# Four table lookups in the opening block, and the odd tile's feature turn and first MLP layer moved into the end of its own block

A Trainium2 kernel in raw Bass, reviewed for correctness before it was run.

## The reference

~~~python
import numpy as np
import jax
import jax.numpy as jnp
def _softmax(x, axis=-1):
    return jax.nn.softmax(x, axis=axis)
def _gelu(x):
    return jax.nn.gelu(x, approximate=True)
def _silu(x):
    return jax.nn.silu(x)
def _sigmoid(x):
    return jax.nn.sigmoid(x)
def _layernorm(x, axis=-1, eps=1e-05):
    m = jnp.mean(x, axis=axis, keepdims=True)
    v = jnp.var(x, axis=axis, keepdims=True)
    return (x - m) / jnp.sqrt(v + eps)
def _scatter_add(tgt, idx, src, axis=0):
    return tgt.at[idx].add(src)
def _segment_sum(src, seg, n):
    return jax.ops.segment_sum(src, seg, n)
kernel_name = 'mk_dlrm_tower_d1_rec_r8_51883a'
def setup_inputs(seed: int=0):
    np.random.seed(seed)
    _w = jnp.asarray
    def _rec_inputs():
        import jax
        import jax.numpy as jnp
        _tk = jax.random.key(seed)
        ids = jnp.stack([jax.random.randint(jax.random.fold_in(_tk, 200 + f), (2048,), 0, v, jnp.int32) for f, v in enumerate([1000, 12500, 125000, 1000, 1250, 12500, 1250, 1000, 12500, 1000, 1250, 1250, 1000, 1000, 1000, 1000, 12500, 1000, 1000, 12500, 1000, 12500, 12500, 1000, 1000, 1250])], axis=1)
        tbl_0 = 0.05 * jax.random.normal(jax.random.fold_in(_tk, 500 + 0), (1000, 128), jnp.float32)
        tbl_1 = 0.05 * jax.random.normal(jax.random.fold_in(_tk, 500 + 1), (12500, 128), jnp.float32)
        tbl_2 = 0.05 * jax.random.normal(jax.random.fold_in(_tk, 500 + 2), (125000, 128), jnp.float32)
        tbl_3 = 0.05 * jax.random.normal(jax.random.fold_in(_tk, 500 + 3), (1000, 128), jnp.float32)
        tbl_4 = 0.05 * jax.random.normal(jax.random.fold_in(_tk, 500 + 4), (1250, 128), jnp.float32)
        tbl_5 = 0.05 * jax.random.normal(jax.random.fold_in(_tk, 500 + 5), (12500, 128), jnp.float32)
        tbl_6 = 0.05 * jax.random.normal(jax.random.fold_in(_tk, 500 + 6), (1250, 128), jnp.float32)
        tbl_7 = 0.05 * jax.random.normal(jax.random.fold_in(_tk, 500 + 7), (1000, 128), jnp.float32)
        tbl_8 = 0.05 * jax.random.normal(jax.random.fold_in(_tk, 500 + 8), (12500, 128), jnp.float32)
        tbl_9 = 0.05 * jax.random.normal(jax.random.fold_in(_tk, 500 + 9), (1000, 128), jnp.float32)
        tbl_10 = 0.05 * jax.random.normal(jax.random.fold_in(_tk, 500 + 10), (1250, 128), jnp.float32)
        tbl_11 = 0.05 * jax.random.normal(jax.random.fold_in(_tk, 500 + 11), (1250, 128), jnp.float32)
        tbl_12 = 0.05 * jax.random.normal(jax.random.fold_in(_tk, 500 + 12), (1000, 128), jnp.float32)
        tbl_13 = 0.05 * jax.random.normal(jax.random.fold_in(_tk, 500 + 13), (1000, 128), jnp.float32)
        tbl_14 = 0.05 * jax.random.normal(jax.random.fold_in(_tk, 500 + 14), (1000, 128), jnp.float32)
        tbl_15 = 0.05 * jax.random.normal(jax.random.fold_in(_tk, 500 + 15), (1000, 128), jnp.float32)
        tbl_16 = 0.05 * jax.random.normal(jax.random.fold_in(_tk, 500 + 16), (12500, 128), jnp.float32)
        tbl_17 = 0.05 * jax.random.normal(jax.random.fold_in(_tk, 500 + 17), (1000, 128), jnp.float32)
        tbl_18 = 0.05 * jax.random.normal(jax.random.fold_in(_tk, 500 + 18), (1000, 128), jnp.float32)
        tbl_19 = 0.05 * jax.random.normal(jax.random.fold_in(_tk, 500 + 19), (12500, 128), jnp.float32)
        tbl_20 = 0.05 * jax.random.normal(jax.random.fold_in(_tk, 500 + 20), (1000, 128), jnp.float32)
        tbl_21 = 0.05 * jax.random.normal(jax.random.fold_in(_tk, 500 + 21), (12500, 128), jnp.float32)
        tbl_22 = 0.05 * jax.random.normal(jax.random.fold_in(_tk, 500 + 22), (12500, 128), jnp.float32)
        tbl_23 = 0.05 * jax.random.normal(jax.random.fold_in(_tk, 500 + 23), (1000, 128), jnp.float32)
        tbl_24 = 0.05 * jax.random.normal(jax.random.fold_in(_tk, 500 + 24), (1000, 128), jnp.float32)
        tbl_25 = 0.05 * jax.random.normal(jax.random.fold_in(_tk, 500 + 25), (1250, 128), jnp.float32)
        _rk = jax.random.fold_in(_tk, 7)
        r_dense_features = -0.000520686 + 1.00062 * jax.random.normal(jax.random.fold_in(_rk, 101), (2048, 128), jnp.float32)
        W_top1 = 0.0405887 * jax.random.normal(jax.random.fold_in(_tk, 801), (607, 512), jnp.float32)
        W_top2 = 0.0441942 * jax.random.normal(jax.random.fold_in(_tk, 802), (512, 256), jnp.float32)
        W_top3 = 0.0625 * jax.random.normal(jax.random.fold_in(_tk, 803), (256, 1), jnp.float32)
        b_top1 = jnp.zeros((512,), jnp.float32)
        b_top2 = jnp.zeros((256,), jnp.float32)
        return (r_dense_features, ids, tbl_0, tbl_1, tbl_2, tbl_3, tbl_4, tbl_5, tbl_6, tbl_7, tbl_8, tbl_9, tbl_10, tbl_11, tbl_12, tbl_13, tbl_14, tbl_15, tbl_16, tbl_17, tbl_18, tbl_19, tbl_20, tbl_21, tbl_22, tbl_23, tbl_24, tbl_25, W_top1, b_top1, W_top2, b_top2, W_top3)
    r_dense_features, ids, tbl_0, tbl_1, tbl_2, tbl_3, tbl_4, tbl_5, tbl_6, tbl_7, tbl_8, tbl_9, tbl_10, tbl_11, tbl_12, tbl_13, tbl_14, tbl_15, tbl_16, tbl_17, tbl_18, tbl_19, tbl_20, tbl_21, tbl_22, tbl_23, tbl_24, tbl_25, W_top1, b_top1, W_top2, b_top2, W_top3 = _rec_inputs()
    def _L0_rec_setup():
        import jax, jax.numpy as jnp
        import numpy as np
        B, F, D = (2048, 26, 128)
        key = jax.random.key(seed)
        k1, k2 = jax.random.split(key)
        dense_features = jax.random.normal(k1, (B, D), dtype=jnp.float32)
        sparse_values = jax.random.normal(k2, (B, F, D), dtype=jnp.float32)
        return {'dense_features': dense_features, 'sparse_values': sparse_values}
    _L0_rec_all = _L0_rec_setup()
    _L0_rec_in = {k: v for k, v in _L0_rec_all.items() if k in ()}
    del _L0_rec_all
    return {'r_dense_features': r_dense_features, 'ids': ids, 'tbl_0': tbl_0, 'tbl_1': tbl_1, 'tbl_2': tbl_2, 'tbl_3': tbl_3, 'tbl_4': tbl_4, 'tbl_5': tbl_5, 'tbl_6': tbl_6, 'tbl_7': tbl_7, 'tbl_8': tbl_8, 'tbl_9': tbl_9, 'tbl_10': tbl_10, 'tbl_11': tbl_11, 'tbl_12': tbl_12, 'tbl_13': tbl_13, 'tbl_14': tbl_14, 'tbl_15': tbl_15, 'tbl_16': tbl_16, 'tbl_17': tbl_17, 'tbl_18': tbl_18, 'tbl_19': tbl_19, 'tbl_20': tbl_20, 'tbl_21': tbl_21, 'tbl_22': tbl_22, 'tbl_23': tbl_23, 'tbl_24': tbl_24, 'tbl_25': tbl_25, 'W_top1': W_top1, 'b_top1': b_top1, 'W_top2': W_top2, 'b_top2': b_top2, 'W_top3': W_top3}
def reference(r_dense_features, ids, tbl_0, tbl_1, tbl_2, tbl_3, tbl_4, tbl_5, tbl_6, tbl_7, tbl_8, tbl_9, tbl_10, tbl_11, tbl_12, tbl_13, tbl_14, tbl_15, tbl_16, tbl_17, tbl_18, tbl_19, tbl_20, tbl_21, tbl_22, tbl_23, tbl_24, tbl_25, W_top1, b_top1, W_top2, b_top2, W_top3):
    import jax
    import jax.numpy as jnp
    def _L0_rec_ref(dense_features, sparse_values):
        import jax, jax.numpy as jnp
        import numpy as np
        B, F, D = (2048, 26, 128)
        sd = jnp.einsum('bfd,bd->bf', sparse_values, dense_features)
        ss = jnp.einsum('bfd,bgd->bfg', sparse_values, sparse_values)
        iu, ju = jnp.triu_indices(F, k=1)
        pairs = ss[:, iu, ju]
        return jnp.concatenate([dense_features, sd, pairs], axis=1)
    e = jnp.stack([tbl_0[ids[:, 0]], tbl_1[ids[:, 1]], tbl_2[ids[:, 2]], tbl_3[ids[:, 3]], tbl_4[ids[:, 4]], tbl_5[ids[:, 5]], tbl_6[ids[:, 6]], tbl_7[ids[:, 7]], tbl_8[ids[:, 8]], tbl_9[ids[:, 9]], tbl_10[ids[:, 10]], tbl_11[ids[:, 11]], tbl_12[ids[:, 12]], tbl_13[ids[:, 13]], tbl_14[ids[:, 14]], tbl_15[ids[:, 15]], tbl_16[ids[:, 16]], tbl_17[ids[:, 17]], tbl_18[ids[:, 18]], tbl_19[ids[:, 19]], tbl_20[ids[:, 20]], tbl_21[ids[:, 21]], tbl_22[ids[:, 22]], tbl_23[ids[:, 23]], tbl_24[ids[:, 24]], tbl_25[ids[:, 25]]], axis=1)
    z = _L0_rec_ref(r_dense_features, e)
    z = z.reshape(z.shape[0], -1)
    h = jnp.concatenate([z, r_dense_features], axis=1)
    h = jnp.maximum(h @ W_top1 + b_top1, 0.0)
    h = jnp.maximum(h @ W_top2 + b_top2, 0.0)
    y = h @ W_top3
    return y
_drawn_inputs = setup_inputs
def setup_inputs(seed=0):
    import zlib
    import numpy as np
    out = dict(_drawn_inputs(seed))
    spreads = {'b_top1': (0.0, 0.1), 'b_top2': (0.0, 0.1)}
    factors = {}
    for name, (base, spread) in spreads.items():
        noise = np.random.default_rng([zlib.crc32(name.encode()), seed]).standard_normal(out[name].shape)
        drawn = base * np.exp(spread * noise) if base else spread * noise
        out[name] = jnp.asarray(drawn.astype(out[name].dtype))
    for name, factor in factors.items():
        out[name] = (out[name] * factor).astype(out[name].dtype)
    return out
~~~

## The kernel before

This version passed the check below.

~~~python
import concourse.bass as bass
from concourse import mybir
from contextlib import ExitStack
def dlrm_tower_kernel(nc, dense, ids, tables, W_top1, b_top1, W_top2, b_top2, W_top3, y):
    fp32 = mybir.dt.float32
    fp32r = mybir.dt.float32r
    fp16 = mybir.dt.float16
    int32 = mybir.dt.int32
    ALU = mybir.AluOpType
    ACT = mybir.ActivationFunctionType
    P = 128
    B, D = dense.shape
    F = len(tables)
    ITEMS = F + 1
    N1, N2 = W_top1.shape[1], W_top2.shape[1]
    N = B // P
    T = 2
    S = N // T
    BS = T * P
    BANK = 512
    GS = 4
    SLOT = P // GS
    GT = P // GS
    FG = 4
    GFILLS = GT // FG
    ACT_QUADRANTS = 3
    MATMUL_TABLES = (12, 13, 14, 15, 17, 18, 20, 23)[:5]
    L = len(MATMUL_TABLES)
    L0 = 2
    PAIRED = 2
    LP = -(-L // PAIRED)
    assert L0 == PAIRED and LP == 3
    V = tables[MATMUL_TABLES[0]].shape[0]
    VC = -(-V // P)
    VP = V // VC
    assert VC * VP == V and V <= 2048 and all(tables[f].shape[0] == V for f in MATMUL_TABLES)
    QUAD = 4
    gathered = [f for f in range(F) if f not in MATMUL_TABLES]
    turned_items = gathered + [F]
    QUADS = -(-len(turned_items) // QUAD)
    TF = T * QUADS
    quad = [turned_items[QUAD * k:QUAD * k + QUAD] for k in range(QUADS)]
    extra = list(MATMUL_TABLES[L0:])
    quad += [extra[k:k + QUAD] for k in range(0, len(extra), QUAD)]
    QUADS0 = len(quad)
    TF0 = T * QUADS0
    assert TF % 2 == 0 and TF0 % 2 == 0
    TURN_AFTER = (0, 1, 3, 4)
    place = gathered + extra
    def runs(items):
        out = []
        for j, f in enumerate(items):
            if out and out[-1][1] + out[-1][2] == f:
                out[-1][2] += 1
            else:
                out.append([j, f, 1])
        return out
    PAIRS = F * (F - 1) // 2
    Z = F + PAIRS
    ZC = 3
    ZK = Z // ZC
    assert ZC * ZK == Z and ZK <= P
    pair_at = [F + f * (F - 1) - f * (f - 1) // 2 for f in range(F)]
    M1, M2 = N1 // P, N2 // P
    def fills_before(s):
        return 0 if isinstance(s, int) and s == 0 else TF * s + TF0 - TF
    def lookups_before(s):
        return 0 if isinstance(s, int) and s == 0 else L * s + L0 - L
    def pairs_before(s):
        return 0 if isinstance(s, int) and s == 0 else LP * s + 1 - LP
    def in_pair(q):
        return min(PAIRED, L - PAIRED * q)
    ctx = ExitStack()
    with ctx:
        def sb(name, shape, dt=fp32):
            return ctx.enter_context(nc.sbuf_tensor(name, shape, dt))
        def pb(name, shape):
            return ctx.enter_context(nc.psum_tensor(name, shape, fp32))
        def sem(name):
            return ctx.enter_context(nc.semaphore(name))
        ids_sb = sb("ids_sb", [P, T, F], int32)
        ids_mm = sb("ids_mm", [P, T, F], int32)
        ids16 = sb("ids16", [P, T, F], fp16)
        rows = [sb(f"rows{j}", [P, len(place), D]) for j in range(2)]
        dense_sb = sb("dense_sb", [P, T, D])
        eT = sb("eT", [P, T, GT, GS, SLOT])
        dT = sb("dT", [P, BS])
        table_hi = sb("table_hi", [VP, L, VC, D], fp32r)
        table_lo = sb("table_lo", [VP, L, VC, D], fp32r)
        row_of = sb("row_of", [VP, VC])
        onehot = [sb(f"onehot{q}", [VP, VC, in_pair(q), BS], fp32r) for q in range(LP)]
        gram_sb = [sb(f"gram_sb{j}", [P, ITEMS, GT]) for j in range(2)]
        gram_i = sb("gram_i", [P, ITEMS, SLOT])
        feats = [sb(f"feats{j}", [P, Z]) for j in range(2)]
        featsT = sb("featsT", [ZK, ZC, P])
        h1T = sb("h1T", [P, M1, P])
        h2T = sb("h2T", [P, M2, P])
        y_sb = sb("y_sb", [P, N])
        w1 = sb("w1", [ZK, ZC, N1])
        w1s = sb("w1s", [P, N1])
        w2 = sb("w2", [P, M1, N2])
        w3 = sb("w3", [P, M2])
        b1 = sb("b1", [P, M1])
        b2 = sb("b2", [P, M2])
        ident = sb("ident", [P, P])
        ident16 = sb("ident16", [P, P], fp16)
        RAW = 2
        raw_table = sb("raw_table", [VP, RAW, VC, D])
        w1d = sb("w1d", [P, 2, N1])
        tp = [pb(f"tp{j}", [P, QUAD, P]) for j in range(2)]
        gm = [pb(f"gm{j}", [P, FG, P]) for j in range(2)]
        mx = [pb(f"mx{j}", [P, BANK]) for j in range(2)]
        idb = [pb(f"idb{j}", [P, PAIRED, BS]) for j in range(2)]
        ids_in = [sem(f"ids_in{t}") for t in range(T)]
        ids_mm_in = sem("ids_mm_in")
        dense_in = [sem(f"dense_in{t}") for t in range(T)]
        table_in = [sem(f"table_in{j}") for j in range(RAW)]
        w1_in = sem("w1_in")
        w1d_in = sem("w1d_in")
        tail_in = sem("tail_in")
        y_out = sem("y_out")
        rows_in = [[sem(f"rows_in{j}_{k}") for k in range(QUADS0)] for j in range(2)]
        pool_steps = sem("pool_steps")
        ident_zero = sem("ident_zero")
        ident_ok = sem("ident_ok")
        row_of_ok = sem("row_of_ok")
        ident16_ok = sem("ident16_ok")
        slots_zero = sem("slots_zero")
        w1s_ok = sem("w1s_ok")
        hi_ok = sem("hi_ok")
        lo_ok = sem("lo_ok")
        ids16_ok = sem("ids16_ok")
        ids_spread = sem("ids_spread")
        onehot_ok = sem("onehot_ok")
        looked_up = sem("looked_up")
        looked_copied = sem("looked_copied")
        turned = sem("turned")
        turned_copied = sem("turned_copied")
        gram_done = sem("gram_done")
        gram_copied = sem("gram_copied")
        gram_copied_act = sem("gram_copied_act")
        gram_turned = sem("gram_turned")
        feats_ok = sem("feats_ok")
        feats_turned = sem("feats_turned")
        featsT_copied = sem("featsT_copied")
        h1_done = sem("h1_done")
        h1_copied = sem("h1_copied")
        h2_done = sem("h2_done")
        h2_copied = sem("h2_copied")
        y_done = sem("y_done")
        y_copied = sem("y_copied")
        block = ctx.enter_context(nc.Block())
        def blocks(eng, body):
            body(0, True, False)
            with eng.Fori(1, S - 1) as s:
                body(s, False, False)
            body(S - 1, False, True)
        @block.sync
        def _(sp):
            ids_t = ids.rearrange("(p n) f -> p n f", n=N)
            dense_t = dense.rearrange("(p n) d -> p n d", n=N)
            table_t = [tables[f].rearrange("(p c) d -> p c d", c=VC) for f in MATMUL_TABLES]
            for t in range(T):
                sp.dma_start(ids_sb[:, t, :], ids_t[:, t, :]).then_inc(ids_in[t], 16)
            sp.dma_start(ids_mm[:, :, :], ids_t[:, 0:T, :]).then_inc(ids_mm_in, 16)
            for j in range(L):
                if j >= RAW:
                    sp.wait_ge(hi_ok, j - RAW + 1)
                    sp.wait_ge(lo_ok, j - RAW + 1)
                sp.dma_start(raw_table[:, j % RAW], table_t[j]).then_inc(table_in[j % RAW], 16)
                if j == 1:
                    for t in range(T):
                        sp.dma_start(dense_sb[:, t, :], dense_t[:, t, :]).then_inc(dense_in[t], 16)
                    sp.dma_start(w1d[:, 0, :], W_top1[0:D, :]).then_inc(w1d_in, 16)
                    sp.dma_start(w1d[:, 1, :], W_top1[D + Z:D + Z + D, :]).then_inc(w1d_in, 16)
            sp.dma_start(w1[:, :, :], W_top1[D:D + Z, :].rearrange("(k p) n -> p k n", p=ZK)).then_inc(w1_in, 16)
            sp.dma_start(w2[:, :, :], W_top2.rearrange("(k p) n -> p k n", p=P)).then_inc(tail_in, 16)
            with nc.allow_non_contiguous_dma(reason="a few hundred words, once"):
                sp.dma_start(w3[:, :], W_top3.rearrange("(k p) n -> p (k n)", p=P)).then_inc(tail_in, 16)
                sp.dma_start(b1[:, :], b_top1.rearrange("(k p) -> p k", p=P)).then_inc(tail_in, 16)
                sp.dma_start(b2[:, :], b_top2.rearrange("(k p) -> p k", p=P)).then_inc(tail_in, 16)
            def next_loads(s, first):
                sp.wait_ge(ids16_ok, s)
                sp.dma_start(ids_mm[:, :, :], ids_t[:, bass.ds(T * s, T), :]).then_inc(ids_mm_in, 16)
                for t in range(T):
                    sp.wait_ge(turned, QUADS0 * (t + 1) if first else fills_before(s - 1) + QUADS * (t + 1))
                    sp.dma_start(ids_sb[:, t:t + 1, :], ids_t[:, bass.ds(T * s + t, 1), :]).then_inc(ids_in[t], 16)
                    sp.dma_start(dense_sb[:, t:t + 1, :],
                                 dense_t[:, bass.ds(T * s + t, 1), :]).then_inc(dense_in[t], 16)
            next_loads(1, True)
            with sp.Fori(2, S) as s:
                next_loads(s, False)
            sp.wait_ge(y_copied, N)
            sp.dma_start(y.rearrange("(p n) c -> p (n c)", n=N), y_sb[:, :]).then_inc(y_out, 16)
            sp.wait_ge(y_out, 16)
        @block.gpsimd
        def _(pool):
            pool.iota(row_of[:, :], pattern=[[1, VC]], base=0, channel_multiplier=VC,
                      allow_small_or_imprecise_dtypes=True).then_inc(row_of_ok, 1)
            pool.memset(ident[:, :], 0.0).then_inc(ident_zero, 1)
            pool.wait_ge(ident_zero, 1)
            pool.affine_select(out=ident[:, :], in_=ident[:, :], compare_op=ALU.not_equal, fill=1.0,
                               base=0, pattern=[[-1, P]], channel_multiplier=1).then_inc(ident_ok, 1)
            def gathers(s, first, second):
                for t in range(T):
                    pool.wait_ge(ids_in[t], 16 * s + 16)
                    pool.sem_inc(pool_steps, 1)
                    for k in range(QUADS0 if first else QUADS):
                        if not first:
                            if second:
                                pool.wait_ge(turned, QUADS0 * t + k + 1)
                            else:
                                pool.wait_ge(turned, fills_before(s - 1) + QUADS * t + k + 1)
                            pool.sem_inc(pool_steps, 1)
                        for f in quad[k]:
                            if f < F:
                                pool.indirect_dma_start(
                                    rows[t % 2][:, place.index(f), :], None, tables[f],
                                    bass.IndirectOffsetOnAxis(ids_sb[:, t, f:f + 1], 0)
                                ).then_inc(rows_in[t % 2][k], 16)
            gathers(0, True, False)
            gathers(1, False, True)
            with pool.Fori(2, S) as s:
                gathers(s, False, False)
        @block.tensor
        def _(pe):
            def shared_bank(n, fill):
                if fill >= 2:
                    kind = fill - 2
                    if kind == 0:
                        pe.wait_ge(featsT_copied, n + 1)
                    elif kind <= M1:
                        pe.wait_ge(h1_copied, M1 * n + kind)
                    else:
                        pe.wait_ge(h2_copied, M2 * n + kind - M1)
                elif not (isinstance(n, int) and n == 0):
                    if fill == 0:
                        pe.wait_ge(h2_copied, M2 * n)
                    else:
                        pe.wait_ge(y_copied, n)
                return mx[fill % 2]
            def spread_ids(s, q):
                pe.wait_ge(ids16_ok, s + 1)
                if q >= 2:
                    pe.wait_ge(onehot_ok, VC * (pairs_before(s) + q - 1))
                elif not (isinstance(s, int) and s == 0):
                    pe.wait_ge(onehot_ok, VC * pairs_before(s))
                for j in range(in_pair(q)):
                    f = MATMUL_TABLES[PAIRED * q + j]
                    for t in range(T):
                        last_mm = pe.matmul(idb[q % 2][:, j, P * t:P * t + P],
                                            ids16[:, t, f:f + 1].to_broadcast([P, P]), ident16[:, :],
                                            start=True, stop=True)
                last_mm.then_inc(ids_spread, 1)
            def look_up(s, j):
                looked = mx[j % 2][:, 0:BS]
                if isinstance(s, int) and s == 0:
                    pe.wait_ge(hi_ok, j + 1)
                    pe.wait_ge(lo_ok, j + 1)
                elif j < 2:
                    if j == 0:
                        pe.wait_ge(h2_copied, M2 * (T * s - 1))
                    else:
                        pe.wait_ge(y_copied, T * s - 1)
                else:
                    pe.wait_ge(looked_copied, lookups_before(s) + j - 1)
                q, h = j // PAIRED, j % PAIRED
                for c in range(VC):
                    pe.wait_ge(onehot_ok, VC * (pairs_before(s) + q) + c + 1)
                    pe.matmul(looked, table_hi[:, j, c, :], onehot[q][:, c, h, :], start=(c == 0), stop=False)
                    last_mm = pe.matmul(looked, table_lo[:, j, c, :], onehot[q][:, c, h, :],
                                        start=False, stop=(c == VC - 1))
                last_mm.then_inc(looked_up, 1)
            def turn(s, first, t, k):
                n = (QUADS0 if first else QUADS) * t + k
                if not (first and n < 2):
                    pe.wait_ge(turned_copied, fills_before(s) + n - 1)
                pe.wait_ge(rows_in[t % 2][k], 16 * sum(f < F for f in quad[k]) * (s + 1))
                if k == QUADS - 1:
                    pe.wait_ge(dense_in[t], 16 * s + 16)
                for j, f in enumerate(quad[k]):
                    src = rows[t % 2][:, place.index(f), :] if f < F else dense_sb[:, t, :]
                    last_mm = pe.transpose(tp[n % 2][:, j, :], src, ident[:, :])
                last_mm.then_inc(turned, 1)
            def gram(s, first, t, between=None):
                pe.wait_ge(turned_copied, fills_before(s) + (QUADS0 if first else QUADS) * (t + 1))
                if t == 0:
                    pe.wait_ge(looked_copied, lookups_before(s + 1))
                for j in range(GFILLS):
                    n = GFILLS * t + j
                    if not (first and n < 2):
                        pe.wait_ge(gram_copied, T * GFILLS * s + n - 1)
                        pe.wait_ge(gram_copied_act, T * GFILLS * s + n - 1)
                    for g in range(FG):
                        i = FG * j + g
                        out = gm[n % 2][:, g, 0:GS * ITEMS].rearrange("p (c f) -> p c f", c=GS)
                        last_mm = pe.matmul(out, eT[:, t, i, :, :].rearrange("p c f -> p (c f)"),
                                            eT[:, t, i, :, 0:ITEMS], start=True, stop=True)
                    last_mm.then_inc(gram_done, 1)
                    if between:
                        between(j)
            def turn_feats(n, t):
                bank = shared_bank(n, 0)
                pe.wait_ge(feats_ok, n + 1)
                for k in range(ZC):
                    last_mm = pe.transpose(bank[0:ZK, P * k:P * k + P], feats[t][:, ZK * k:ZK * k + ZK],
                                           ident[:, :])
                last_mm.then_inc(feats_turned, 1)
            def layer1(n, t):
                for m in range(M1):
                    acc = shared_bank(n, 1 + m)[:, 0:P]
                    pe.matmul(acc, w1s[:, P * m:P * m + P], dT[:, P * t:P * t + P], start=True, stop=False)
                    if m == 0:
                        pe.wait_ge(featsT_copied, n + 1)
                    for k in range(ZC):
                        last_mm = pe.matmul(acc, w1[:, k, P * m:P * m + P], featsT[:, k, :],
                                            start=False, stop=(k == ZC - 1))
                    last_mm.then_inc(h1_done, 1)
            def layer2(n):
                for m in range(M2):
                    acc = shared_bank(n, 1 + M1 + m)[:, 0:P]
                    for k in range(M1):
                        if m == 0:
                            pe.wait_ge(h1_copied, M1 * n + k + 1)
                        last_mm = pe.matmul(acc, w2[:, k, P * m:P * m + P], h1T[:, k, :],
                                            start=(k == 0), stop=(k == M1 - 1))
                    last_mm.then_inc(h2_done, 1)
            def layer3(n):
                bank = shared_bank(n, 1 + M1 + M2)
                for k in range(M2):
                    pe.wait_ge(h2_copied, M2 * n + k + 1)
                    last_mm = pe.matmul(bank[:, 0:1], h2T[:, k, :], w3[:, k:k + 1],
                                        start=(k == 0), stop=(k == M2 - 1))
                last_mm.then_inc(y_done, 1)
            def whole_block(s, first, last):
                quads = QUADS0 if first else QUADS
                def between(j):
                    if not last and j < 2:
                        spread_ids(s + 1, j)
                    if j == 4:
                        turn(s, first, 1, 0)
                gram(s, first, 0, between)
                if not first:
                    turn_feats(T * s - 1, 1)
                    layer1(T * s - 1, 1)
                    turn(s, first, 1, 1)
                    layer2(T * s - 1)
                    layer3(T * s - 1)
                else:
                    turn(s, first, 1, 1)
                turn_feats(T * s, 0)
                turn(s, first, 1, 2)
                layer1(T * s, 0)
                turn(s, first, 1, 3)
                layer2(T * s)
                if not last:
                    spread_ids(s + 1, 2)
                layer3(T * s)
                for k in range(4, quads):
                    turn(s, first, 1, k)
                gram(s, first, 1)
                if not last:
                    if first:
                        pe.wait_ge(hi_ok, L)
                        pe.wait_ge(lo_ok, L)
                    for j in range(L):
                        look_up(s + 1, j)
                        if j in TURN_AFTER:
                            turn(s + 1, False, 0, TURN_AFTER.index(j))
                    for k in range(len(TURN_AFTER), QUADS):
                        turn(s + 1, False, 0, k)
            pe.wait_ge(ident16_ok, 1)
            spread_ids(0, 0)
            for j in range(L0):
                look_up(0, j)
            pe.wait_ge(ident_ok, 1)
            for k in range(QUADS0):
                turn(0, True, 0, k)
            pe.wait_ge(slots_zero, 1)
            pe.wait_ge(w1_in, 16)
            pe.wait_ge(w1s_ok, 1)
            pe.wait_ge(tail_in, 64)
            blocks(pe, whole_block)
            turn_feats(N - 1, 1)
            layer1(N - 1, 1)
            layer2(N - 1)
            layer3(N - 1)
        @block.scalar
        def _(act):
            def looked_out(s, j):
                act.wait_ge(looked_up, lookups_before(s) + j + 1)
                f = MATMUL_TABLES[j]
                act.activation(eT[:, :, :, :, f].rearrange("p t i c -> p t c i"),
                               mx[j % 2][:, 0:BS].rearrange("p (t c i) -> p t c i", t=T, c=GS),
                               ACT.Copy).then_inc(looked_copied, 1)
            def items_out(s, first, t, k):
                n = (QUADS0 if first else QUADS) * t + k
                act.wait_ge(turned, fills_before(s) + n + 1)
                if k == QUADS - 1:
                    act.activation(dT[:, P * t:P * t + P], tp[n % 2][:, len(quad[k]) - 1, :], ACT.Copy)
                for j, f, m in runs(quad[k]):
                    last_copy = act.activation(
                        eT[:, t, :, :, f:f + m].rearrange("p i c f -> p f c i"),
                        tp[n % 2][:, j:j + m, :].rearrange("p f (c i) -> p f c i", c=GS), ACT.Copy)
                last_copy.then_inc(turned_copied, 1)
            def quadrant_out(t, j, n, c):
                q = slice(SLOT * c, SLOT * c + SLOT)
                return act.activation(gram_sb[t % 2][q, :, FG * j:FG * j + FG].rearrange("p g i -> p i g"),
                                      gm[n % 2][q, :, ITEMS * c:ITEMS * c + ITEMS], ACT.Copy)
            def grams_out(s, first, t, between=None):
                for j in range(GFILLS):
                    n = GFILLS * t + j
                    act.wait_ge(gram_done, T * GFILLS * s + n + 1)
                    if j == 0 and not (first and t < 2):
                        act.wait_ge(gram_turned, T * s + t - 1)
                    for c in range(ACT_QUADRANTS):
                        last_copy = quadrant_out(t, j, n, c)
                    last_copy.then_inc(gram_copied_act, 1)
                    if between:
                        between(j)
            def feats_out(n):
                act.wait_ge(feats_turned, n + 1)
                act.activation(featsT[:, :, :], mx[0][0:ZK, 0:ZC * P].rearrange("p (k b) -> p k b", k=ZC),
                               ACT.Copy).then_inc(featsT_copied, 1)
            def h1_out(n):
                for m in range(M1):
                    act.wait_ge(h1_done, M1 * n + m + 1)
                    act.activation(h1T[:, m, :], mx[(1 + m) % 2][:, 0:P], ACT.Relu,
                                   bias=b1[:, m:m + 1]).then_inc(h1_copied, 1)
            def h2_out(n):
                for m in range(M2):
                    act.wait_ge(h2_done, M2 * n + m + 1)
                    act.activation(h2T[:, m, :], mx[(1 + M1 + m) % 2][:, 0:P], ACT.Relu,
                                   bias=b2[:, m:m + 1]).then_inc(h2_copied, 1)
            def y_out_of_psum(n):
                act.wait_ge(y_done, n + 1)
                act.activation(y_sb[:, n:n + 1] if isinstance(n, int) else y_sb[:, bass.ds(n, 1)],
                               mx[(1 + M1 + M2) % 2][:, 0:1], ACT.Copy).then_inc(y_copied, 1)
            def whole_block(s, first, last):
                quads = QUADS0 if first else QUADS
                def between(j):
                    if j == 4:
                        items_out(s, first, 1, 0)
                grams_out(s, first, 0, between)
                if not first:
                    feats_out(T * s - 1)
                    h1_out(T * s - 1)
                    items_out(s, first, 1, 1)
                    h2_out(T * s - 1)
                    y_out_of_psum(T * s - 1)
                else:
                    items_out(s, first, 1, 1)
                feats_out(T * s)
                items_out(s, first, 1, 2)
                h1_out(T * s)
                items_out(s, first, 1, 3)
                h2_out(T * s)
                y_out_of_psum(T * s)
                for k in range(4, quads):
                    items_out(s, first, 1, k)
                grams_out(s, first, 1)
                if not last:
                    for j in range(L):
                        looked_out(s + 1, j)
                        if j in TURN_AFTER:
                            items_out(s + 1, False, 0, TURN_AFTER.index(j))
                    for k in range(len(TURN_AFTER), QUADS):
                        items_out(s + 1, False, 0, k)
            for j in range(L):
                act.wait_ge(table_in[j % RAW], 16 * (j // RAW + 1))
                act.activation(table_hi[:, j, :, :], raw_table[:, j % RAW], ACT.Copy).then_inc(hi_ok, 1)
                if 1 <= j <= L0:
                    looked_out(0, j - 1)
            for k in range(QUADS0):
                items_out(0, True, 0, k)
            act.wait_ge(tail_in, 64)
            blocks(act, whole_block)
            feats_out(N - 1)
            h1_out(N - 1)
            h2_out(N - 1)
            y_out_of_psum(N - 1)
        @block.vector
        def _(dve):
            def convert_ids(s):
                dve.wait_ge(ids_mm_in, 16 * s + 16)
                if not (isinstance(s, int) and s == 0):
                    dve.wait_ge(ids_spread, pairs_before(s))
                for j, f, m in runs(MATMUL_TABLES):
                    last_op = dve.tensor_copy(ids16[:, :, f:f + m], ids_mm[:, :, f:f + m])
                last_op.then_inc(ids16_ok, 1)
            def compare_ids(s, q, chunks=range(VC)):
                dve.wait_ge(ids_spread, pairs_before(s) + q + 1)
                for c in chunks:
                    dve.tensor_scalar(onehot[q][:, c, :, :], idb[q % 2][0:VP, 0:in_pair(q), :], row_of[:, c:c + 1],
                                      None, ALU.is_equal).then_inc(onehot_ok, 1)
            def grams_out(s, first, t, last, pair):
                for j in range(GFILLS):
                    n = GFILLS * t + j
                    dve.wait_ge(gram_done, T * GFILLS * s + n + 1)
                    for c in range(ACT_QUADRANTS, GS):
                        q = slice(SLOT * c, SLOT * c + SLOT)
                        last_op = dve.tensor_copy(
                            gram_sb[t % 2][q, :, FG * j:FG * j + FG].rearrange("p g i -> p i g"),
                            gm[n % 2][q, :, ITEMS * c:ITEMS * c + ITEMS])
                    last_op.then_inc(gram_copied, 1)
                    if not last and j < VC // 2:
                        compare_ids(s + 1, pair, range(j, j + 1))
            def gram_turn(s, first, t):
                dve.wait_ge(gram_copied, T * GFILLS * s + GFILLS * (t + 1))
                dve.wait_ge(gram_copied_act, T * GFILLS * s + GFILLS * (t + 1))
                if not (first and t == 0):
                    dve.wait_ge(feats_ok, T * s + t)
                dve.transpose(gram_i[:, :, :].rearrange("p g f -> p (g f)"),
                              gram_sb[t % 2][:, :, :].rearrange("p g i -> p (g i)")).then_inc(gram_turned, 1)
            def feats_out(s, first, t):
                dve.wait_ge(gram_turned, T * s + t + 1)
                if not (first and t < 2):
                    dve.wait_ge(feats_turned, T * s + t - 1)
                z = feats[t % 2]
                for f in range(F - 1):
                    dve.tensor_copy(z[:, pair_at[f]:pair_at[f] + F - 1 - f], gram_i[:, f, f + 1:F])
                dve.tensor_copy(z[:, 0:F], gram_i[:, F, 0:F]).then_inc(feats_ok, 1)
            def whole_block(s, first, last):
                if not last:
                    convert_ids(s + 1)
                    dve.wait_ge(looked_up, lookups_before(s + 1))
                grams_out(s, first, 0, last, 0)
                gram_turn(s, first, 0)
                feats_out(s, first, 0)
                if not last:
                    compare_ids(s + 1, 0, range(VC // 2, VC))
                    compare_ids(s + 1, 1)
                grams_out(s, first, 1, last, 2)
                gram_turn(s, first, 1)
                feats_out(s, first, 1)
                if not last:
                    compare_ids(s + 1, 2, range(VC // 2, VC))
            dve.memset(eT[:, :, :, :, ITEMS:SLOT].rearrange("p t i c f -> p (t i c) f"), 0.0).then_inc(slots_zero, 1)
            dve.wait_ge(ident_ok, 1)
            dve.tensor_copy(ident16[:, :], ident[:, :]).then_inc(ident16_ok, 1)
            convert_ids(0)
            dve.wait_ge(row_of_ok, 1)
            for j in range(L):
                dve.wait_ge(hi_ok, j + 1)
                dve.tensor_tensor(table_lo[:, j, :, :], raw_table[:, j % RAW], table_hi[:, j, :, :].bitcast(fp32),
                                  ALU.subtract).then_inc(lo_ok, 1)
                if j == 0:
                    compare_ids(0, 0)
            dve.wait_ge(w1d_in, 32)
            dve.tensor_tensor(w1s[:, :], w1d[:, 0, :], w1d[:, 1, :], ALU.add).then_inc(w1s_ok, 1)
            blocks(dve, whole_block)
def kernel(**inputs):
    import numpy as _np
    import concourse.bacc as _bacc
    from concourse import mybir as _mybir
    from concourse.bass_utils import run_bass_kernel_spmd as _run
    nc = _bacc.Bacc("TRN2", target_bir_lowering=False, num_devices=1)
    arrays, aps = {}, {}
    for name in inputs:
        a = _np.ascontiguousarray(inputs[name])
        arrays[f"in_{name}_dram"] = a
        aps[name] = nc.dram_tensor(f"in_{name}_dram", a.shape, _mybir.dt.from_np(a.dtype), kind="ExternalInput").ap()
    n_tables = aps["ids"].shape[1]
    y = nc.dram_tensor("out_0_dram", (aps["ids"].shape[0], 1), _mybir.dt.float32, kind="ExternalOutput").ap()
    dlrm_tower_kernel(nc, aps["r_dense_features"], aps["ids"], [aps[f"tbl_{f}"] for f in range(n_tables)],
                      aps["W_top1"], aps["b_top1"], aps["W_top2"], aps["b_top2"], aps["W_top3"], y)
    r = _run(nc, [arrays], core_ids=[0])
    return r.results[0]["out_0_dram"]
~~~

## The change

The change raises the number of tables looked up by one-hot matmul in the first block from two to four, so only one extra table is gathered there. It also re-staggers the tower. The odd tile's feature transpose and layer 1 now run at the end of their own block, behind the next block's lookups, while layers 2 and 3 and the item turns are interleaved more finely to keep TensorE and ScalarE busy. The lookups start on the other shared PSUM bank so that the two `mx` banks keep alternating, and `shared_bank` takes an extra argument for fills that follow lookups.

~~~diff
--- before.py
+++ after.py
@@ -25,12 +25,12 @@
     GFILLS = GT // FG
     ACT_QUADRANTS = 3
     MATMUL_TABLES = (12, 13, 14, 15, 17, 18, 20, 23)[:5]
     L = len(MATMUL_TABLES)
-    L0 = 2
+    L0 = 4
     PAIRED = 2
     LP = -(-L // PAIRED)
-    assert L0 == PAIRED and LP == 3
+    assert L0 % PAIRED == 0 and LP == 3
     V = tables[MATMUL_TABLES[0]].shape[0]
     VC = -(-V // P)
     VP = V // VC
     assert VC * VP == V and V <= 2048 and all(tables[f].shape[0] == V for f in MATMUL_TABLES)
@@ -44,9 +44,9 @@
     quad += [extra[k:k + QUAD] for k in range(0, len(extra), QUAD)]
     QUADS0 = len(quad)
     TF0 = T * QUADS0
     assert TF % 2 == 0 and TF0 % 2 == 0
-    TURN_AFTER = (0, 1, 3, 4)
+    TURN_AFTER = (0, 1, 2, 3, L - 2, L - 2)
     place = gathered + extra
     def runs(items):
         out = []
         for j, f in enumerate(items):
@@ -66,9 +66,9 @@
         return 0 if isinstance(s, int) and s == 0 else TF * s + TF0 - TF
     def lookups_before(s):
         return 0 if isinstance(s, int) and s == 0 else L * s + L0 - L
     def pairs_before(s):
-        return 0 if isinstance(s, int) and s == 0 else LP * s + 1 - LP
+        return 0 if isinstance(s, int) and s == 0 else LP * s + L0 // PAIRED - LP
     def in_pair(q):
         return min(PAIRED, L - PAIRED * q)
     ctx = ExitStack()
     with ctx:
@@ -223,17 +223,18 @@
             with pool.Fori(2, S) as s:
                 gathers(s, False, False)
         @block.tensor
         def _(pe):
-            def shared_bank(n, fill):
+            def shared_bank(n, fill, s_next):
                 if fill >= 2:
-                    kind = fill - 2
-                    if kind == 0:
+                    if fill == 2:
                         pe.wait_ge(featsT_copied, n + 1)
-                    elif kind <= M1:
-                        pe.wait_ge(h1_copied, M1 * n + kind)
+                    elif fill <= 2 + M1:
+                        pe.wait_ge(h1_copied, M1 * n + fill - 2)
                     else:
-                        pe.wait_ge(h2_copied, M2 * n + kind - M1)
+                        pe.wait_ge(h2_copied, M2 * n + fill - 2 - M1)
+                elif s_next is not None:
+                    pe.wait_ge(looked_copied, lookups_before(s_next + 1) - 1 + fill)
                 elif not (isinstance(n, int) and n == 0):
                     if fill == 0:
                         pe.wait_ge(h2_copied, M2 * n)
                     else:
@@ -252,19 +253,19 @@
                                             ids16[:, t, f:f + 1].to_broadcast([P, P]), ident16[:, :],
                                             start=True, stop=True)
                 last_mm.then_inc(ids_spread, 1)
             def look_up(s, j):
-                looked = mx[j % 2][:, 0:BS]
+                looked = mx[(j + L) % 2][:, 0:BS]
                 if isinstance(s, int) and s == 0:
                     pe.wait_ge(hi_ok, j + 1)
                     pe.wait_ge(lo_ok, j + 1)
-                elif j < 2:
-                    if j == 0:
+                if j >= 2:
+                    pe.wait_ge(looked_copied, lookups_before(s) + j - 1)
+                elif not (isinstance(s, int) and s == 0):
+                    if (j + L) % 2 == 0:
                         pe.wait_ge(h2_copied, M2 * (T * s - 1))
                     else:
                         pe.wait_ge(y_copied, T * s - 1)
-                else:
-                    pe.wait_ge(looked_copied, lookups_before(s) + j - 1)
                 q, h = j // PAIRED, j % PAIRED
                 for c in range(VC):
                     pe.wait_ge(onehot_ok, VC * (pairs_before(s) + q) + c + 1)
                     pe.matmul(looked, table_hi[:, j, c, :], onehot[q][:, c, h, :], start=(c == 0), stop=False)
@@ -298,36 +299,36 @@
                                             eT[:, t, i, :, 0:ITEMS], start=True, stop=True)
                     last_mm.then_inc(gram_done, 1)
                     if between:
                         between(j)
-            def turn_feats(n, t):
-                bank = shared_bank(n, 0)
+            def turn_feats(n, t, s_next=None):
+                bank = shared_bank(n, 0, s_next)
                 pe.wait_ge(feats_ok, n + 1)
                 for k in range(ZC):
                     last_mm = pe.transpose(bank[0:ZK, P * k:P * k + P], feats[t][:, ZK * k:ZK * k + ZK],
                                            ident[:, :])
                 last_mm.then_inc(feats_turned, 1)
-            def layer1(n, t):
-                for m in range(M1):
-                    acc = shared_bank(n, 1 + m)[:, 0:P]
+            def layer1(n, t, chunks=range(M1), s_next=None):
+                for m in chunks:
+                    acc = shared_bank(n, 1 + m, s_next)[:, 0:P]
                     pe.matmul(acc, w1s[:, P * m:P * m + P], dT[:, P * t:P * t + P], start=True, stop=False)
                     if m == 0:
                         pe.wait_ge(featsT_copied, n + 1)
                     for k in range(ZC):
                         last_mm = pe.matmul(acc, w1[:, k, P * m:P * m + P], featsT[:, k, :],
                                             start=False, stop=(k == ZC - 1))
                     last_mm.then_inc(h1_done, 1)
-            def layer2(n):
-                for m in range(M2):
-                    acc = shared_bank(n, 1 + M1 + m)[:, 0:P]
+            def layer2(n, chunks=range(M2)):
+                for m in chunks:
+                    acc = shared_bank(n, 1 + M1 + m, None)[:, 0:P]
                     for k in range(M1):
                         if m == 0:
                             pe.wait_ge(h1_copied, M1 * n + k + 1)
                         last_mm = pe.matmul(acc, w2[:, k, P * m:P * m + P], h1T[:, k, :],
                                             start=(k == 0), stop=(k == M1 - 1))
                     last_mm.then_inc(h2_done, 1)
             def layer3(n):
-                bank = shared_bank(n, 1 + M1 + M2)
+                bank = shared_bank(n, 1 + M1 + M2, None)
                 for k in range(M2):
                     pe.wait_ge(h2_copied, M2 * n + k + 1)
                     last_mm = pe.matmul(bank[:, 0:1], h2T[:, k, :], w3[:, k:k + 1],
                                         start=(k == 0), stop=(k == M2 - 1))
@@ -340,38 +341,45 @@
                     if j == 4:
                         turn(s, first, 1, 0)
                 gram(s, first, 0, between)
                 if not first:
-                    turn_feats(T * s - 1, 1)
-                    layer1(T * s - 1, 1)
-                    turn(s, first, 1, 1)
                     layer2(T * s - 1)
+                turn(s, first, 1, 1)
+                if not first:
                     layer3(T * s - 1)
-                else:
-                    turn(s, first, 1, 1)
                 turn_feats(T * s, 0)
                 turn(s, first, 1, 2)
-                layer1(T * s, 0)
+                layer1(T * s, 0, range(M1 // 2))
                 turn(s, first, 1, 3)
-                layer2(T * s)
+                layer1(T * s, 0, range(M1 // 2, M1))
+                turn(s, first, 1, 4)
+                layer2(T * s, [0])
+                for k in range(5, quads):
+                    turn(s, first, 1, k)
+                layer2(T * s, [1])
                 if not last:
                     spread_ids(s + 1, 2)
-                layer3(T * s)
-                for k in range(4, quads):
-                    turn(s, first, 1, k)
-                gram(s, first, 1)
-                if not last:
+                def between(j):
+                    if j == 0:
+                        layer3(T * s)
+                gram(s, first, 1, between)
+                if last:
+                    turn_feats(T * s + 1, 1)
+                    layer1(T * s + 1, 1)
+                else:
                     if first:
                         pe.wait_ge(hi_ok, L)
                         pe.wait_ge(lo_ok, L)
                     for j in range(L):
                         look_up(s + 1, j)
-                        if j in TURN_AFTER:
-                            turn(s + 1, False, 0, TURN_AFTER.index(j))
-                    for k in range(len(TURN_AFTER), QUADS):
-                        turn(s + 1, False, 0, k)
+                        for k in range(QUADS):
+                            if TURN_AFTER[k] == j:
+                                turn(s + 1, False, 0, k)
+                    turn_feats(T * s + 1, 1, s)
+                    layer1(T * s + 1, 1, range(M1), s)
             pe.wait_ge(ident16_ok, 1)
             spread_ids(0, 0)
+            spread_ids(0, 1)
             for j in range(L0):
                 look_up(0, j)
             pe.wait_ge(ident_ok, 1)
             for k in range(QUADS0):
@@ -380,19 +388,17 @@
             pe.wait_ge(w1_in, 16)
             pe.wait_ge(w1s_ok, 1)
             pe.wait_ge(tail_in, 64)
             blocks(pe, whole_block)
-            turn_feats(N - 1, 1)
-            layer1(N - 1, 1)
             layer2(N - 1)
             layer3(N - 1)
         @block.scalar
         def _(act):
             def looked_out(s, j):
                 act.wait_ge(looked_up, lookups_before(s) + j + 1)
                 f = MATMUL_TABLES[j]
                 act.activation(eT[:, :, :, :, f].rearrange("p t i c -> p t c i"),
-                               mx[j % 2][:, 0:BS].rearrange("p (t c i) -> p t c i", t=T, c=GS),
+                               mx[(j + L) % 2][:, 0:BS].rearrange("p (t c i) -> p t c i", t=T, c=GS),
                                ACT.Copy).then_inc(looked_copied, 1)
             def items_out(s, first, t, k):
                 n = (QUADS0 if first else QUADS) * t + k
                 act.wait_ge(turned, fills_before(s) + n + 1)
@@ -421,15 +427,15 @@
             def feats_out(n):
                 act.wait_ge(feats_turned, n + 1)
                 act.activation(featsT[:, :, :], mx[0][0:ZK, 0:ZC * P].rearrange("p (k b) -> p k b", k=ZC),
                                ACT.Copy).then_inc(featsT_copied, 1)
-            def h1_out(n):
-                for m in range(M1):
+            def h1_out(n, chunks=range(M1)):
+                for m in chunks:
                     act.wait_ge(h1_done, M1 * n + m + 1)
                     act.activation(h1T[:, m, :], mx[(1 + m) % 2][:, 0:P], ACT.Relu,
                                    bias=b1[:, m:m + 1]).then_inc(h1_copied, 1)
-            def h2_out(n):
-                for m in range(M2):
+            def h2_out(n, chunks=range(M2)):
+                for m in chunks:
                     act.wait_ge(h2_done, M2 * n + m + 1)
                     act.activation(h2T[:, m, :], mx[(1 + M1 + m) % 2][:, 0:P], ACT.Relu,
                                    bias=b2[:, m:m + 1]).then_inc(h2_copied, 1)
             def y_out_of_psum(n):
@@ -442,31 +448,34 @@
                     if j == 4:
                         items_out(s, first, 1, 0)
                 grams_out(s, first, 0, between)
                 if not first:
-                    feats_out(T * s - 1)
-                    h1_out(T * s - 1)
-                    items_out(s, first, 1, 1)
                     h2_out(T * s - 1)
+                items_out(s, first, 1, 1)
+                if not first:
                     y_out_of_psum(T * s - 1)
-                else:
-                    items_out(s, first, 1, 1)
                 feats_out(T * s)
                 items_out(s, first, 1, 2)
-                h1_out(T * s)
+                h1_out(T * s, range(M1 // 2))
                 items_out(s, first, 1, 3)
-                h2_out(T * s)
-                y_out_of_psum(T * s)
-                for k in range(4, quads):
+                h1_out(T * s, range(M1 // 2, M1))
+                items_out(s, first, 1, 4)
+                h2_out(T * s, [0])
+                for k in range(5, quads):
                     items_out(s, first, 1, k)
-                grams_out(s, first, 1)
+                h2_out(T * s, [1])
+                def between(j):
+                    if j == 0:
+                        y_out_of_psum(T * s)
+                grams_out(s, first, 1, between)
                 if not last:
                     for j in range(L):
                         looked_out(s + 1, j)
-                        if j in TURN_AFTER:
-                            items_out(s + 1, False, 0, TURN_AFTER.index(j))
-                    for k in range(len(TURN_AFTER), QUADS):
-                        items_out(s + 1, False, 0, k)
+                        for k in range(QUADS):
+                            if TURN_AFTER[k] == j:
+                                items_out(s + 1, False, 0, k)
+                feats_out(T * s + 1)
+                h1_out(T * s + 1)
             for j in range(L):
                 act.wait_ge(table_in[j % RAW], 16 * (j // RAW + 1))
                 act.activation(table_hi[:, j, :, :], raw_table[:, j % RAW], ACT.Copy).then_inc(hi_ok, 1)
                 if 1 <= j <= L0:
@@ -474,10 +483,8 @@
             for k in range(QUADS0):
                 items_out(0, True, 0, k)
             act.wait_ge(tail_in, 64)
             blocks(act, whole_block)
-            feats_out(N - 1)
-            h1_out(N - 1)
             h2_out(N - 1)
             y_out_of_psum(N - 1)
         @block.vector
         def _(dve):
@@ -543,10 +550,10 @@
             for j in range(L):
                 dve.wait_ge(hi_ok, j + 1)
                 dve.tensor_tensor(table_lo[:, j, :, :], raw_table[:, j % RAW], table_hi[:, j, :, :].bitcast(fp32),
                                   ALU.subtract).then_inc(lo_ok, 1)
-                if j == 0:
-                    compare_ids(0, 0)
+                if j < L0 // PAIRED:
+                    compare_ids(0, j)
             dve.wait_ge(w1d_in, 32)
             dve.tensor_tensor(w1s[:, :], w1d[:, 0, :], w1d[:, 1, :], ALU.add).then_inc(w1s_ok, 1)
             blocks(dve, whole_block)
 def kernel(**inputs):
~~~

## The check

The check is the build for the chip, then a run in the instruction-level simulator with its race detector on. The run must end, and the outputs must be finite and agree with the reference within bounds. The ways it can end:

A. it passes
B. a data race: two accesses to the same memory (SBUF, PSUM or DRAM) that nothing orders, a PSUM bank conflict among them
C. a semaphore race: a wait that different increments can meet, or an increment or clear that is not ordered with a wait and can change what the wait sees
D. deadlock or hang: instructions wait on each other for ever, whether the build finds the cycle, the simulator stops, or the run times out
E. NaN or inf turns up in an output or on the way
F. wrong values: finite, but they differ from the reference by more than the check allows
G. a read of memory that was never written or still holds another tile's data, or an access out of bounds
H. the build refuses the kernel: no space, an operand or instruction that the hardware rules do not allow, or a check of the builder such as low-precision accumulation
I. the chip stops the program with an error

## The review, before the run

Constants: L=5, L0=4, LP=3, VC=8, M1=4, M2=2, QUADS=6, QUADS0=7. For s≥1, `lookups_before(s)` = 5s−1, `pairs_before(s)` = 3s−1 and `fills_before(s)` = 12s+2.

**Least trusted: the `mx` banks at the end of a non-last block.** Lookups use `mx[(j + L) % 2]`, so j=0..4 land in banks 1,0,1,0,1. `turn_feats` (fill 0, bank 0) and `layer1` m=0 (fill 1, bank 1) follow. Fill 0 must wait for the copy of lookup j=3, and fill 1 for the copy of j=4.

The guard is `pe.wait_ge(looked_copied, lookups_before(s_next + 1) - 1 + fill)`. The lookups just issued are `look_up(s + 1, j)`, so the total after them is `lookups_before(s + 2)`. The calls are `turn_feats(T * s + 1, 1, s)` and `layer1(T * s + 1, 1, range(M1), s)`, which pass s and not s+1.

At s=0 the waits are for 3 and 4; the needed values are 8 and 9. `gram(s, first, 0)` already waited for `lookups_before(s + 1)` = 4, so both guards are empty.

Other orderings that might cover this:
- Bank 0: `TURN_AFTER` is (0,1,2,3,3,3). Turn k=5 waits for `turned_copied` ≥ `fills_before(s+1)`+4, so `items_out` k=3 is finished. ScalarE runs that after `looked_out` j=3, so bank 0 is ordered by luck.
- Bank 1: `look_up` j=4 itself waits only for copies of j≤2. After it PE waits for `feats_ok`, which DVE raised before the last `onehot` chunks that lookup 4 consumed. Three transposes into bank 0 follow.
- `layer1` m=0 then issues `pe.matmul(acc, w1s[...], dT[...], start=True, stop=False)` into `mx[1][:, 0:128]`. The wait on `featsT_copied`, which would imply `looked_out` j=4 is done, comes after that matmul.

Thus PE's write of `mx[1]` and ScalarE's read of `mx[1][:, 0:BS]` in `looked_out(s+1, 4)` have no order. They share bytes, bank and quadrants. The Trainium skill's PSUM page calls a TensorE write beside a ScalarE read of one bank and quadrant a collision. It occurs first at the end of block 0 and again in every non-last block.

**Checked and safe**
- Opening: `spread_ids(0,0)` and `(0,1)` use separate `idb` buffers. DVE's `compare_ids(0, j)` for j<2 needs only those. ScalarE's `looked_out(0, j-1)` needs hi/lo of table j−1: hi is already produced, and lo needs nothing from ScalarE that comes later. No cycle.
- `look_up(s+1, 0)` waits `y_copied` ≥ 2s+1 (bank 1), and j=1 waits `h2_copied` ≥ 2(2s+1) (bank 0). Both are right.
- Other fills: 2 waits on `featsT_copied`, 3..6 on `h1_copied` 4n+1..4n+4, 7 on `h2_copied` 2n+1. Right.
- Last block: `s_next` is None, so the waits are `h2_copied` 2n and `y_copied` n. Right.
- First tile: fills 0 and 1 skip their wait, but `gram(0)` waited for all four lookup copies.
- PE and ScalarE interleave turns, layers and grams in matching order; turn k needs only copy k−2. No deadlock found.
- `h1T`, `h2T`, `featsT`: ScalarE waits for `h2_done`, `y_done` and `h1_done` of the previous tile before overwriting each.
- `dT` half 1 is written before `gram(s, 1)` and read by `layer1` afterwards; its next write follows `h1_out`.
- `onehot_ok`: `spread_ids(1, 2)` waits for 24, that is 16 plus all of pair 0. Right.
- Block 0's extra quad is [17]; TF0=14 stays even, so `tp` parity holds.
- Apart from `rows`, which shrinks from 24 to 22 places, and tables 14 and 15 in block 0, now looked up by matmul as in the later blocks, shapes, dtypes, space and numerics are unchanged.

If the detector missed it, layer-1 partial sums could reach table 17's column of `eT`, giving wrong values.

A 3%, B 90%, C 1%, D 2%, E 0.5%, F 2%, G 0.5%, H 0.5%, I 0.5%

Forecast: B

## The result

The version failed with a data race.

~~~text
PsumBankConflict: PSUM bank conflict (core 0): Activation READ(mx1) and the earlier PE WRITE(mx1) both use PSUM bank 5, partitions 0-31, and nothing orders them: the earlier instruction is PE instruction #327 and engine Activation is only synchronized with PE instructions through #323. Two engines may not access one 2048-byte PSUM bank within the same 32-partition quadrant at the same time, reads included and whether or not their bytes overlap (here partitions 0-127 on PE and 0-127 on Activation): the bank is one single-ported RAM per partition and the hardware does not arbitrate. On trn2 the NEFF runs to completion and NRT reports TRAINIUM_NC_ERROR_TYPE_PSUM_COLLISION (NRT_EXEC_COMPLETED_WITH_ERR, code 1004), a colliding read can return corrupted data and a colliding Activation or DVE write is mostly dropped; measured for every pairing of a PE write, an Activation read or write and a DVE read or write in one block, clean across quadrants and across banks. Order the two with a semaphore wait, or put them on different banks. (neuron-cc's scheduler fences such pairs, in a pass concourse does not run; Tile serializes the accesses to each PSUM bank.)
Prior Instruction I-1140 :  PE Matmult wait:S[looked_copied]>=4 out=[dt.float32@mx1_set:[[512, 128], [1, 128]]] in=[dt.float32@dT_set+128:[[256, 128], [1, 128]], dt.float32@w1s_set:[[512, 128], [1, 128]]] start_tensor_calc=True stop_tensor_calc=False tile_size=(128, 128) tile_position=(0, 0) 
Current Instruction I-2166 : ACT Activation wait:S[looked_up]>=9 out=[dt.float32@eT_set+17:[[8192, 128], [4096, 2], [32, 4], [128, 32]]] in=[dt.float32@mx1_set:[[512, 128], [1, 256]], 0, 1, 0] func=ActivationFunctionType.Copy  update:S[looked_copied]++1
~~~

## The repair

A later version passed the same check. Against the failing version:

~~~diff
--- before.py
+++ after.py
@@ -374,8 +374,8 @@
                         for k in range(QUADS):
                             if TURN_AFTER[k] == j:
                                 turn(s + 1, False, 0, k)
-                    turn_feats(T * s + 1, 1, s)
-                    layer1(T * s + 1, 1, range(M1), s)
+                    turn_feats(T * s + 1, 1, s + 1)
+                    layer1(T * s + 1, 1, range(M1), s + 1)
             pe.wait_ge(ident16_ok, 1)
             spread_ids(0, 0)
             spread_ids(0, 1)
~~~

## Why

**The cause.** In every block but the last, the change puts the odd tile's `turn_feats` and `layer1` directly behind the five lookups for block s+1. These share the two `mx` banks. In the version before, that work stood in the following block, after that block's `gram(s, first, 0)`, whose wait `pe.wait_ge(looked_copied, lookups_before(s + 1))` already covered every lookup copy made for that following block. After the move a new guard has to do that job.

That guard is in `shared_bank`:

`pe.wait_ge(looked_copied, lookups_before(s_next + 1) - 1 + fill)`

`lookups_before(x + 1)` counts lookups through block x. The lookups just issued are `look_up(s + 1, j)`, so `s_next` must be s+1. The calls pass s:

`turn_feats(T * s + 1, 1, s)`
`layer1(T * s + 1, 1, range(M1), s)`

**The arithmetic, end of block 0 (s=0).** L=5 and L0=4, so `lookups_before(1)` is 4 and `lookups_before(2)` is 9. Fill 0 waits for 3 and fill 1 for 4. `gram(0, True, 0)` had already waited for 4, so neither guard holds PE back.

`look_up(1, 4)` uses `mx[(4 + 5) % 2]`, which is `mx[1]`. ScalarE empties it in `looked_out(1, 4)`, which waits for `looked_up` ≥ 4+4+1 = 9 and raises `looked_copied` to 9. Fill 1, `layer1` with m=0, also writes `mx[1]`, so it needs 9 and asks for 4.

**The tool's message.** Each operand can be counted out:
- The prior instruction waits for `looked_copied` ≥ 4, writes 128 columns of `mx1`, and reads `dT` from offset 128 and `w1s`. This is the first matmul of `layer1(1, 1, ...)`.
- The current instruction waits for `looked_up` ≥ 9, reads 256 columns of `mx1` and writes `eT` at +17. This is `looked_out(1, 4)`, for table 17.
- ScalarE is synchronised through PE #323 and the conflict is with #327. If waits are not numbered, that gap fits three `turn_feats` transposes and then this matmul, with #323 the last matmul of lookup 4.
- `tp` and `gm` take two banks each at one bank per tensor, which puts `mx1` in bank 5.

The other waits do not help. The `feats_ok` count was raised by VectorE before the last one-hot chunks that lookup 4 needed. The `featsT_copied` wait, which would imply that `looked_out(1, 4)` had finished, comes after the conflicting matmul.

**The repair.** Both calls now pass `s + 1`. At s=0 fill 0 waits for 8, the copy of j=3 from `mx[0]`, and fill 1 waits for 9, the copy of j=4 from `mx[1]`. For s≥1 the guards are 5s+8 and 5s+9, again the last two copies. ScalarE makes those copies before `feats_out`, without needing these fills, so no cycle arises. The repair is a cure: PE now waits for the read it had been racing.

The `layer1` line removes the reported conflict. The `turn_feats` line repairs the same wrong count for bank 0. There `turn` k=5, issued after lookup 3, waits for the copy of item turn k=3, which ScalarE issues after `looked_out` j=3. No conflict on `mx0` was reported. The repair has no other lines.

**Not settled.** Each line alone is not run. The run stopped at the first conflict, so the same fault in later blocks follows from the code only.

## On a chip

It can do harm on a chip: a PE write and a ScalarE read of one bank and quadrant may overlap, which the Trainium skill's PSUM page says raises a collision error (status 1004), with mostly wrong data for the reader. Even without overlap in time, the code lets the layer-1 product overwrite table 17's lookup for the next block before it is copied. How often the timing lines up on a chip is not shown.

## The review in hindsight

The forecast was right and named the cause, the engines and the bank. The deciding step put numbers on the guard: "At s=0 the waits are for 3 and 4; the needed values are 8 and 9." It then ruled out the other orderings, noting that the `featsT_copied` wait comes after the first `layer1` matmul. The tool's waits (`looked_copied` ≥ 4 on PE, and `looked_up` ≥ 9, the ninth lookup, on ScalarE), its `mx1` and its `eT` offset 17 all match that account.

It also separated the bank-0 guard, equally wrong but covered by `turn` k=5, from the bank-1 guard, which nothing covered. The report names bank 5 only, which agrees. No real flaw shows in the steps that decided it.

## What to carry to other kernels

When work moves to the other side of a wait that used to protect a shared PSUM bank, evaluate the new guard with real counts, and compare its threshold with the count that the last reader of that bank raises. A guard whose threshold an earlier wait of the same engine on the same semaphore has already reached orders nothing more, as long as the count only grows. Check each bank separately, because an unrelated wait may order one and leave its neighbour open. Check also where a covering wait stands, since one placed after the first write to the bank comes too late.
